# A change to a kernel

A Trainium2 kernel in raw Bass. Each change is traced through the code before it is run; then its result is given, and at the end why.

## The inputs

The reference program's inputs, by name, type and shape:

~~~text
x: float32 [32, 56, 128]
ctx_768: float32 [32, 1500, 96]
L0_attn_wq: float32 [128, 128]
L0_attn_wk: float32 [128, 128]
L0_attn_wv: float32 [128, 128]
L0_xattn_Wq: float32 [128, 128]
L0_xattn_bq: float32 [128]
L0_xattn_Wk: float32 [96, 128]
L0_xattn_bk: float32 [128]
L0_xattn_Wv: float32 [96, 128]
L0_xattn_bv: float32 [128]
L0_xattn_Wo: float32 [128, 128]
L0_xattn_bo: float32 [128]
L0_ffn_Wr: float32 [128, 8]
L0_ffn_W1: float32 [8, 128, 512]
L0_ffn_W2: float32 [8, 512, 128]
~~~

## The kernel

This version passes the check below. Parts that the changes do not touch are left out, as marked.

~~~python
import math
from contextlib import ExitStack
import concourse.bass as bass
from concourse import mybir
F32 = mybir.dt.float32
F32R = mybir.dt.float32r
I32 = mybir.dt.int32
ALU = mybir.AluOpType
ACT = mybir.ActivationFunctionType
AX = mybir.AxisListType
B, S, D = 32, 56, 128
NK, DC = 1500, 96
H, DH = 16, 8
NE, FF, TOPK = 8, 512, 2
CAP = max(math.ceil(B * S * TOPK * 1.25 / NE), 1)
EPS, CLAMP = 1e-5, 10000.0
TT = 2 * S
NT = B // 2
QT = 4
NQ = NT // QT
QC = QT * TT
CK = 125
NC = NK // CK
KB = 500
# ... lines 25 to 30 stand in the diff
NEG = -3.0e38
HQ = H * S
RG = HQ // 128
HG = H // 4
# ... lines 35 to 37 left out
VC = 4 * (V3 + V1)
PLAIN = 9000.0
ARENA = 19700
PRIME = 4
# ... lines 42 to 48 stand in the diff
    def sem(name):
        return stack.enter_context(nc.semaphore(name))
    with stack:
        psum = stack.enter_context(nc.psum_tensor("psum", [128, 8, 512], F32))
        bank = [psum[:, i, :] for i in range(8)]
        ident = sb("ident", [128, 128])
# ... lines 55 to 59 left out
        expert_rows = sb("expert_rows", [128, 128])
        before_rows = sb("before_rows", [128, 128])
        ones = sb("ones", [128, 128])
        minus_half = sb("minus_half", [128, QT])
# ... lines 64 to 69 left out
        WkA = sb("WkA", [DC + 1, 128])
        WvA = sb("WvA", [DC + 1, 128])
        WoP = sb("WoP", [128, SLOTS, 128])
        bo_row = sb("bo_row", [1, 128])
        Wr_sb = sb("Wr_sb", [128, NE])
        x1_all = sb("x1_all", [TT, NT, D])
# ... lines 76 to 84 stand in the diff
        four_heads = sb("four_heads", [DC, 4])
        sum_rows = sb("sum_rows", [128, 128])
        sum_row = sb("sum_row", [128, 1])
        arena = sb("arena", [128, ARENA])
        used = [0]
        whole = arena[:]
        def at(parts, *shape, place=None):
            n = math.prod(shape)
            o = used[0]
            used[0] += n
            place = whole if place is None else place
            assert used[0] <= place.shape[-1], used[0]
            v = place[0:parts, o:o + n]
            if len(shape) == 2:
                v = v.rearrange("p (a b) -> p a b", b=shape[1])
            elif len(shape) == 3:
                v = v.rearrange("p (a b c) -> p a b c", b=shape[1], c=shape[2])
            return v
        Qs_all = at(DC, HG, B * S)
        start = used[0]
        def quad_buffers(place):
            new = lambda *shape: at(*shape, place=place)
            return Quad(xq=new(TT, QT, D), xT=new(128, QC), u=new(128, QC), v=new(TT, QT, D), s=new(TT, QT, TT), e=new(TT, QT, TT),
                        aT=new(TT, QT, TT), nm=new(TT, QT), rs=new(TT, QT), ri=new(TT, QT), y=new(TT, QT, D), xn=new(TT, QT, D),
                        stats=new(TT, QT, 6), mv=new(TT, QT, 2), ve=new(TT, QT), rstd=new(TT, QT), pad=new(1, 1))
        first = quad_buffers(whole)
        after1 = used[0]
        used[0] = 0
# ... lines 113 to 119 stand in the diff
        P2 = [at(CK, HQ) for _ in range(2)]
        K_lo = at(128, NK)
        O_sb = at(128, SLOTS * S)
        R_sb = at(128, SLOTS * S)
        mx = at(128, RG, NB)
        used[0] = max(used[0], after1)
# ... lines 126 to 134 left out
        used[0] = start
# ... lines 136 to 156 left out
        used[0] = 0
        x2T = at(128, NT * TT)
        pr = at(TT, NT, NE)
# ... lines 160 to 165 left out
        gsel = at(TT, NE, NT)
        G = at(128, TT)
        gscr = at(128, TT)
        gtm = at(128, TT)
        eqm = at(128, TT)
        pref = at(128, TT)
        cand = at(128, 1)
        fac = at(128, 1)
# ... lines 174 to 181 stand in the diff
        flag_int = sb("flag_int", [1, 1], I32)
        zrow = sb("zrow", [128, TT])
        thr = sb("thr", [128, 1])
        stepv = sb("stepv", [128, 1])
        dve_step = sem("dve_step")
        clamp_step = sem("clamp_step")
        pool_step = sem("pool_step")
        consts = sem("consts")
        weights = sem("weights")
        w_ps = sem("w_ps"); w_ev = sem("w_ev")
        S1 = {n: sem("s1_" + n) for n in ("x0", "x1q", "s", "split", "xTp", "xT", "up", "u", "vp", "v", "sp", "max", "e", "a", "aTp", "aT", "op",
                                          "y", "ve", "rstd", "xn", "x1", "xnTp", "xnT", "qp", "q")}
# ... lines 194 to 205 stand in the diff
            with eng.Fori(1, B // 2 - 2) as i:
                for par in range(2):
                    period(i * 2 + par, par, i)
            for b in range(B - 4, B + 1):
                period(b, b % 2, b // 2)
        def pieces(c):
            if c < 6:
                return [(1, 9 + 2 * c), (1, 10 + 2 * c)]
# ... lines 214 to 219 stand in the diff
        @block.sync
        def _(sp):
            for t, src in ((w_sb["wq"], wq), (w_sb["wk"], wk), (w_sb["wv"], wv), (w_sb["xWq"], xWq), (w_sb["xWo"], xWo)):
                sp.dma_start(t[:], src).then_inc(weights, 16)
            sp.dma_start(bq_col[:], xbq.rearrange("(p a) -> p a", a=1)).then_inc(weights, 16)
            sp.dma_start(WkA[0:DC, :], xWk).then_inc(weights, 16)
            sp.dma_start(WkA[DC:DC + 1, :], xbk.rearrange("(a p) -> a p", a=1)).then_inc(weights, 16)
            sp.dma_start(WvA[0:DC, :], xWv).then_inc(weights, 16)
            sp.dma_start(WvA[DC:DC + 1, :], xbv.rearrange("(a p) -> a p", a=1)).then_inc(weights, 16)
            sp.dma_start(bo_row[:], xbo.rearrange("(a p) -> a p", a=1)).then_inc(weights, 16)
            sp.dma_start(Wr_sb[:], Wr).then_inc(weights, 16)
            for s_ in primed:
                sp.sem_inc(s_, PRIME)
            xv = x.rearrange("(n t b) s d -> n (b s) t d", t=QT, b=2)
            def load_tokens(n, h):
                sp.wait_ge(S1["y"], n - 1 + PRIME)
                sp.dma_start(quads1[h].xq, xv[bass.ds(n, 1), :, :, :].rearrange("a p t d -> (a p) t d")).then_inc(S1[X_OF[h]], 16)
# ... lines 237 to 249 left out
            def load_context(b):
                sp.dma_start(C2, cv[bass.ds(b, 1), :, :, :].rearrange("a p c d -> (a p) c d")).then_inc(D_["c"], 16)
            load_context(0)
            stack_queries(NQ // 2 - 1)
            def period(b, par, half):
                if has(b, 1):
# ... lines 256 to 258 left out
                    for q, part in ((2, K_lo), (0, K_hi[:, 1 - par]), (1, K_hi[:, 1 - par])):
                        for g in range(HG):
                            sp.dma_start(K_st[32 * q:32 * q + 32, 1 - par, g, :].bitcast(F32), part[32 * g:32 * g + 32, :].bitcast(F32))\
                              .then_inc(D_[f"{'klo' if q == 2 else 'khi'}{1 - par}"], 16)
# ... lines 263 to 265 left out
                if has(b, 1):
                    sp.wait_ge(F["mr"], b + 2 + PRIME)
                    last_row = Q_st[DC:DC + 1, 1 - par].rearrange("a g h q -> a (g h q)")
                    for j in range(RG):
                        sp.dma_start(last_row[:, 128 * j:128 * j + 128].bitcast(F32), max_row[j:j + 1, :].bitcast(F32)).then_inc(D_["mrow"], 16)
            periods(sp, period)
            sp.wait_ge(F["flag"], 1 + PRIME)
            clamped = sp.value_load(flag_int[0:1, 0:1], min_val=0, max_val=1)
# ... lines 274 to 292 stand in the diff
            n = [0]
            def step(ins):
                n[0] += 1
                ins.then_inc(pool_step, 1)
                pool.wait_ge(pool_step, n[0])
# ... lines 298 to 306 left out
            g.tensor_copy(perm[:, 3, :].rearrange("p (g c) -> p g c", c=32)[:, :, 1:V1],
                          ident[:, 96:128].rearrange("p (g c) -> p g c", c=DH)).then_inc(consts, 1)
# ... lines 309 to 342 left out
            with pool.Fori(0, NQ // 2) as i:
                for h in range(2):
# ... lines 345 to 347 left out
                    g.tensor_tensor(q.rstd, q.ve, minus_half[0:TT], ALU.pow).then_inc(S1["rstd"], 1)
            pool.wait_ge(S1["q"], NQ + PRIME)
            pool.wait_ge(D_["q"], 16 * 3 * HG * (NQ // 2))
            def period(b, par, half):
                if has(b, 2):
                    if not isinstance(b, int) or b >= 0:
                        pool.wait_ge(F["ap"], (b + 1) * AP_ + PRIME)
                    g.tensor_tensor(Q_bd[:, par], Qt_all[:, bass.ds((b + 2) * S, S)].unsqueeze(1).to_broadcast([128, H, S]),
                                    head_rows[:].unsqueeze(2).to_broadcast([128, H, S]), ALU.mult).then_inc(F["qa"], 1)
                if has(b, 1):
                    if not isinstance(b, int) or b >= 1:
                        pool.wait_ge(F["bp"], b * NC + PRIME)
                    g.tensor_tensor(Q_st[0:DC, 1 - par], Qs_all[:, :, bass.ds((b + 1) * S, S)].unsqueeze(2).to_broadcast([DC, HG, 4, S]),
                                    four_heads[:].unsqueeze(1).unsqueeze(3).to_broadcast([DC, HG, 4, S]), ALU.mult).then_inc(F["qs"], 1)
                if has(b, 2):
                    for n in range(NB):
                        pool.wait_ge(F["khi"], b * NB + (2 * NB + n + 1) + PRIME)
                        low = K_lo[:, n * KB:n * KB + KB]
                        g.tensor_tensor(low.bitcast(F32R), low, K_hi[:, par, n * KB:n * KB + KB].bitcast(F32), ALU.subtract).then_inc(F["klo"], 1)
            periods(pool, period)
            pool.wait_ge(F["flag"], 1 + PRIME)
            with pool.Fori(0, NQ // 2) as i:
                for h in range(2):
                    q = quads3[h]
# ... lines 372 to 380 stand in the diff
            with act.Fori(0, NQ // 2) as i:
                for h in range(2):
                    act.wait_ge(S1["xTp"], i * 2 + (h + 1) + PRIME)
                    a.copy(quads1[h].xT, bank[0][:, 0:QC]).then_inc(S1["xT"], 1)
                for h in range(2):
                    act.wait_ge(S1["up"], i * 2 + (h + 1) + PRIME)
                    a.copy(quads1[h].u, bank[1][:, 0:QC]).then_inc(S1["u"], 1)
                    act.wait_ge(S1["vp"], i * 2 + (h + 1) + PRIME)
                    a.copy(quads1[h].v, bank[2][0:TT, :].rearrange("p (t d) -> p t d", t=QT)).then_inc(S1["v"], 1)
                for h in range(2):
                    act.wait_ge(S1["max"], i * 2 + (h + 1) + PRIME)
                    a.activation(quads1[h].e, quads1[h].s, ACT.Exp).then_inc(S1["e"], 1)
                for h in range(2):
                    act.wait_ge(S1["aTp"], i * 2 + (h + 1) + PRIME)
                    a.copy(quads1[h].aT, bank[4][0:TT, 0:QC].rearrange("p (t k) -> p t k", t=QT)).then_inc(S1["aT"], 1)
                for h in range(2):
                    act.wait_ge(S1["xnTp"], i * 2 + (h + 1) + PRIME)
                    a.copy(quads1[h].xT, bank[6][:, 0:QC]).then_inc(S1["xnT"], 1)
                    act.wait_ge(S1["xn"], i * 2 + (h + 1) + PRIME)
                    a.copy(x1_all[:, bass.ts(i * 2 + h, QT), :], quads1[h].xn).then_inc(S1["x1"], 1)
            act.wait_ge(F["ready"], 2 + PRIME)
            def period(b, par, half):
                for c in range(NC):
# ... lines 404 to 432 left out
                    if c in V_SLOTS and has(b, 1):
# ... lines 434 to 437 left out
                        src = bank[7][0:CK, :].rearrange("p (c k) -> p c k", c=4)
# ... lines 439 to 441 left out
                        a.copy(one[:, :, :, 1:V1], src[:, :, 96:128].rearrange("p c (m r) -> p c m r", r=DH)).then_inc(F["v"], 1)
# ... lines 443 to 445 left out
            with act.If(clamped > 0), act.Fori(0, B) as i:
                for n in range(NB):
                    act.wait_ge(S2["cTp"], i + 1 + PRIME)
                    a.copy(ctxT[0:DC, n * KB:n * KB + KB], bank[n][0:DC, 0:KB]).then_inc(S2["cT"], 1)
                for n in range(NB):
                    act.wait_ge(S2["kp"], i + 1 + PRIME)
                    a.copy(KT[:, n * KB:n * KB + KB], bank[n][:, 0:KB]).then_inc(S2["k"], 1)
                for n in range(NB):
                    act.wait_ge(S2["vp"], i + 1 + PRIME)
                    a.copy(V[:, 4 * n:4 * n + 4, :], bank[3 + n][0:CK, :].rearrange("p (c d) -> p c d", c=4)).then_inc(S2["v"], 1)
                for j in range(G2):
                    act.wait_ge(S2["m"], i * G2 + j + 1 + PRIME)
                    act.wait_ge(S2["pTp"], i * G2 + j + PRIME)
                    a.activation(P[:], Sc[:], ACT.Exp, bias=negmax[:], accum_out=rowsum[:]).then_inc(S2["e"], 1)
                    for n in range(NB):
                        act.wait_ge(S2["pTp"], i * G2 + j + 1 + PRIME)
                        a.copy(PT[:, 4 * n:4 * n + 4, :], bank[3 + n][0:CK, 0:4 * TT].rearrange("p (c q) -> p c q", c=4)).then_inc(S2["pT"], 1)
                act.wait_ge(S2["otp"], i + 1 + PRIME)
                a.copy(OT[:], bank[7][:, 0:2 * S].rearrange("p (a q) -> p a q", a=2)).then_inc(S2["ot"], 1)
# ... lines 465 to 480 stand in the diff
            done = [0]
            def tie(base, sem_=dve_step):
                def step(ins):
                    done[0] += 1
# ... lines 485 to 496 stand in the diff
                for h, q in enumerate(quads):
                    v.memset(q.pad, 0.0)
                    for t in range(QT):
                        last = v.bn_aggr(q.mv[:, t, :], q.stats[:, t, :])
                    both(h, last)
                for h, q in enumerate(quads):
                    v.tensor_scalar(q.ve, q.mv[:, :, 1], EPS, None, ALU.add).then_inc(S_["ve"], 1)
# ... lines 504 to 510 stand in the diff
                    done[0] += 1
                    ins.then_inc(dve_step, 1)
                    if h == 1:
                        dve.wait_ge(dve_step, base + done[0])
                return both
# ... lines 516 to 525 left out
            with dve.Fori(0, NQ // 2) as i:
                done[0] = base0
                both = tie_both(i * K1)
                for h, q in enumerate(quads1):
                    dve.wait_ge(S1["sp"], i * 2 + (h + 1) + PRIME)
                    v.scalar_tensor_tensor(q.s, bank[3][0:TT, 0:QC].rearrange("p (t q) -> p t q", t=QT), float(D) ** -0.5,
                                           other_batch[:].unsqueeze(1).to_broadcast([TT, QT, TT]), ALU.mult, ALU.add).then_inc(S1["s"], 1)
# ... lines 533 to 535 left out
                for h, q in enumerate(quads1):
                    v.tensor_tensor(q.s, q.s, q.nm.unsqueeze(2).to_broadcast([TT, QT, TT]), ALU.subtract).then_inc(S1["max"], 1)
                for h, q in enumerate(quads1):
                    dve.wait_ge(S1["e"], i * 2 + (h + 1) + PRIME)
                    both(h, v.reduce_sum(q.rs, q.e, AX.X))
                for h, q in enumerate(quads1):
                    both(h, v.reciprocal(q.ri, q.rs))
                for h, q in enumerate(quads1):
# ... lines 544 to 550 stand in the diff
                for h in range(2):
                    dve.wait_ge(S1["q"], i * 2 + (h + 1) + PRIME)
                    both(h, v.tensor_scalar(Q_hi[:, bass.ts(i * 2 + h, QC)], Qt_all[:, bass.ts(i * 2 + h, QC)], 1.0, None, ALU.mult))
                for h in range(2):
                    cols = bass.ts(i * 2 + h, QC)
                    v.tensor_tensor(Q_lo[:, cols], Qt_all[:, cols], Q_hi[:, cols].bitcast(F32), ALU.subtract).then_inc(S1["split"], 1)
# ... lines 557 to 559 left out
            dve.wait_ge(S1["split"], NQ + PRIME)
# ... lines 561 to 618 left out
            with dve.If(clamped > 0):
# ... lines 620 to 625 left out
                with dve.Fori(0, B) as i:
# ... lines 627 to 632 left out
                    for j in range(G2):
# ... lines 634 to 636 left out
                        src = psum[0:TT, 0:NB, 0:KB]
# ... lines 638 to 647 left out
                        v.scalar_tensor_tensor(Om[:, 16 * j:16 * j + 16].rearrange("p (a d) -> p a d", a=2),
                                               bank[6][0:TT, 0:16].rearrange("p (a d) -> p a d", a=2), rinv[:],
                                               pair_rows[:].unsqueeze(2).to_broadcast([TT, 2, DH]), ALU.mult, ALU.mult).then_inc(S2["om"], 1)
                    dve.wait_ge(S2["osp"], i + 1 + PRIME)
                    v.tensor_scalar(OS_all[:, :, bass.ts(i, S)], bank[6][:, 0:SLOTS * S].rearrange("p (s q) -> p s q", s=SLOTS), 1.0, None, ALU.mult).then_inc(S2["os"], 1)
                    v.tensor_scalar(OM_all[:, :, bass.ds(i, 1)], bank[6][:, SLOTS * S:2 * SLOTS * S].rearrange("p (s q) -> p s q", s=SLOTS)[:, :, 0:1], 1.0 / NK,
                                    None, ALU.mult).then_inc(S2["os"], 1)
# ... lines 655 to 657 left out
                v.tensor_scalar(nan_mask[:], numbers[:], float(NK), None, ALU.is_lt).then_inc(S2["nanrow"], 1)
# ... lines 659 to 661 left out
                dve.wait_ge(S2["os"], 2 * B + PRIME)
                v.copy_predicated(OS_all[:].rearrange("p s (b q) -> p (s b) q", q=S), nan_int.unsqueeze(2).to_broadcast([128, SLOTS * B, S]),
                                  OM_all[:].rearrange("p s b -> p (s b)").unsqueeze(2).to_broadcast([128, SLOTS * B, S])).then_inc(S2["fix"], 1)
# ... lines 665 to 668 left out
            with dve.Fori(0, NQ // 2) as i:
                done[0] = base0
                both = tie_both(i * K3)
                for h in range(2):
                    dve.wait_ge(S3["op"], i * 2 + (h - 1) + PRIME)
# ... lines 674 to 680 stand in the diff
                assert done[0] - base0 == K3, done[0] - base0
            done[0] = base0 + (NQ // 2) * K3
            step = tie(0)
            def wide(t):
                return t[:].unsqueeze(2).to_broadcast([TT, NT, NE])
            dve.wait_ge(S4["lg"], 1 + PRIME)
            lg = bank[7][0:TT, 0:NT * NE].rearrange("p (t e) -> p t e", e=NE)
            step(v.reduce_max(m1[:], lg, AX.X))
            v.tensor_tensor(pr[:], lg, wide(m1), ALU.subtract).then_inc(S4["pr"], 1)
# ... lines 690 to 694 left out
            for k in range(TOPK):
# ... lines 696 to 703 left out
                else:
                    step(v.tensor_tensor(mask[:], mask[:], hot[:], ALU.add))
            step(v.tensor_scalar(pw[:], pr[:], 1.0, None, ALU.add))
            step(v.tensor_tensor(pw[:], pw[:], mask[:], ALU.mult))
            step(v.tensor_tensor(pr[:], pr[:], mask[:], ALU.mult))
# ... lines 709 to 778 stand in the diff
            mm = t_.matmul
            pe.wait_ge(weights, 16 * 12)
            pe.wait_ge(consts, 1)
            mm(bank[0][:, 0:128], w_sb["wq"][:], w_sb["wk"][:], start=True, stop=True)
            t_.transpose(bank[1][:, 0:128], w_sb["wv"][:], ident[:])
# ... lines 784 to 787 left out
            with pe.Fori(0, NQ // 2) as i:
# ... lines 789 to 795 left out
                for h, q in enumerate(quads1):
# ... lines 797 to 799 left out
                    mm(bank[1][:, 0:QC], qk[:], q.xT, start=True, stop=True).then_inc(S1["up"], 1)
# ... lines 801 to 826 left out
                for h, q in enumerate(quads1):
                    n = i * 2 + h
                    pe.wait_ge(S1["xn"], n + 1 + PRIME)
                    pe.wait_ge(S1["xnT"], n + PRIME)
# ... lines 831 to 833 left out
                for h, q in enumerate(quads1):
                    n = i * 2 + h
                    pe.wait_ge(S1["xnT"], n + 1 + PRIME)
                    pe.wait_ge(S1["x1"], n + 1 + PRIME)
                    pe.wait_ge(S1["q"], n + PRIME)
                    mm(bank[7][:, 0:QC], w_sb["xWq"][:], q.xT, start=True, stop=True).then_inc(S1["qp"], 1)
            pe.wait_ge(consts, 2)
            pe.wait_ge(S1["q"], NQ + PRIME)
            def period(b, par, half):
                for c in range(NC):
                    if has(b, 0):
                        if c == 0:
                            pe.wait_ge(D_[f"khi{par}"], (half + 1) * (16 * 2 * HG))
                            pe.wait_ge(D_[f"klo{par}"], (half + 1) * (16 * HG))
                            pe.wait_ge(D_["mrow"], (b + 1) * (16 * RG))
                            pe.wait_ge(F["qs"], b + 1 + PRIME)
                        if not (isinstance(b, int) and b == 0 and c < 2):
# ... lines 851 to 857 stand in the diff
                            pe.wait_ge(D_["c"], (b + 3) * 16)
                            if not isinstance(b, int) or b >= 0:
                                pe.wait_ge(F["v"], (b + 1) * NB + PRIME)
# ... lines 861 to 869 left out
                    if 3 <= c < 6 and has(b, 2):
# ... lines 871 to 875 left out
                        mm(bank[7][:, 0:KB], WkA[:], ctxT2[:, par, n * KB:n * KB + KB], start=True, stop=True).then_inc(F["kp"], 1)
# ... lines 877 to 921 left out
                    if has(b, ago):
# ... lines 923 to 928 left out
                        weights_, values = P2[k % 2], V2[(par + ago) % 2]
# ... lines 930 to 941 left out
            with pe.If(clamped > 0):
# ... lines 943 to 991 left out
                mm(bank[0][:, 0:1], ones[0:TT, :], nan_mask[:], start=True, stop=True).then_inc(S2["nanall"], 1)
            with pe.Fori(0, NQ // 2) as i:
                for h in range(2):
                    n = i * 2 + h
                    pe.wait_ge(S3["osq"], n + 1 + PRIME)
                    pe.wait_ge(S3["y"], n + PRIME)
# ... lines 998 to 1001 left out
                    last.then_inc(S3["op"], 1)
                for h, q in enumerate(quads3):
                    n = i * 2 + h
                    pe.wait_ge(S3["xn"], n + 1 + PRIME)
                    pe.wait_ge(S3["xnT"], n + PRIME)
                    for t in range(QT):
                        last = t_.transpose(bank[6][:, TT * t:TT * t + TT], q.xn[:, t, :], ident[0:TT, 0:TT])
                    last.then_inc(S3["xnTp"], 1)
            pe.wait_ge(S3["xnT"], NQ + PRIME)
            for t in range(NT):
# ... lines 1012 to 1045 stand in the diff
    return t[:].rearrange("p (n k) -> p n k", k=cols)
_INS = ["x", "ctx_768", "L0_attn_wq", "L0_attn_wk", "L0_attn_wv", "L0_xattn_Wq", "L0_xattn_bq", "L0_xattn_Wk",
        "L0_xattn_bk", "L0_xattn_Wv", "L0_xattn_bv", "L0_xattn_Wo", "L0_xattn_bo", "L0_ffn_Wr", "L0_ffn_W1", "L0_ffn_W2"]
def kernel(**inputs):
# ... lines 1050 to 1052 left out
    nc = bacc.Bacc("TRN2", target_bir_lowering=False, num_devices=1)
    arrays, args = {}, []
    for name in _INS:
        a = np.ascontiguousarray(inputs[name])
# ... lines 1057 to 1062 stand in the diff
~~~

## The check

Each version is built for the chip and then run in the instruction-level simulator with its race detector on. The run must end, and the outputs must be finite and agree with the reference within bounds. A version can fail by a data race, a semaphore race, a deadlock, NaN or inf, wrong values, a read of memory that it has not written, or a refusal by the build. The simulator fills memory that was never written with NaN and refuses most reads of bytes that still belong to an earlier tile.

## Change 1, to the kernel above

~~~diff
--- before.py
+++ after.py
@@ -25,6 +25,8 @@
 NB = NK // KB
 G2 = H // 2
 X_OF = ("x0", "x1q")
+UNITS = NE * NQ
+ROUNDS = 7 + 23 + 2
 V_SLOTS = (9, 10, 11)
 SLOTS = 4
 FC = FF // 128
@@ -42,7 +44,7 @@
 class Quad:
     def __init__(self, **buffers):
         self.__dict__.update(buffers)
-def decoder_kernel(nc, x, ctx_in, wq, wk, wv, xWq, xbq, xWk, xbk, xWv, xbv, xWo, xbo, Wr, W1, W2, out):
+def decoder_kernel(nc, gate_rows, x, ctx_in, wq, wk, wv, xWq, xbq, xWk, xbk, xWv, xbv, xWo, xbo, Wr, W1, W2, out):
     stack = ExitStack()
     def sb(name, shape, dt=F32):
         return stack.enter_context(nc.sbuf_tensor(name, shape, dt))
@@ -76,9 +78,8 @@
         x2_all = x1_all
         Qt_all = sb("Qt_all", [128, B * S])
         OS_all = sb("OS_all", [128, SLOTS, B * S])
-        hT = OS_all
         K_hi = sb("K_hi", [128, 2, NK], F32R)
-        K_st = sb("K_st", [DC + 1, 2, HG, NK], F32R)
+        K_st = sb("K_st", [128, 2, HG, NK], F32R)
         Q_st = sb("Q_st", [DC + 1, 2, HG, 4, S], F32R)
         Q_bd = sb("Q_bd", [128, 2, H, S], F32R)
         max_row = sb("max_row", [RG, 128], F32R)
@@ -113,7 +114,20 @@
         quads1 = [first, quad_buffers(OS_all[:].rearrange("p s n -> p (s n)"))]
         used[0] = after1
         quads3 = [first, quad_buffers(whole)]
+        in_place = used[0]
         OSq = [at(128, SLOTS, QC) for _ in range(2)]
+        used[0] = in_place
+        gates = [at(128, NQ, QC) for _ in range(2)]
+        used[0] = 0
+        results = at(128, UNITS // 2, QC, place=OS_all[:].rearrange("p s n -> p (s n)"))
+        y_sum = Qt_all[:].rearrange("p (q n) -> p q n", q=NQ)
+        x_hi = K_hi[:].rearrange("p a k -> p (a k)")[:, 0:B * S]
+        x_lo = Q_bd[:].rearrange("p a h q -> p (a h q)")
+        used[0] = 0
+        expert_place = K_st[:].rearrange("p a g k -> p (a g k)")
+        h_hi, h_lo = [[at(128, FC, QC, place=expert_place) for _ in range(2)] for _ in range(2)]
+        w1_hi, w1_lo = [[at(128, FF, place=expert_place) for _ in range(2)] for _ in range(2)]
+        w2_hi, w2_lo = [[at(128, FC, 128, place=expert_place) for _ in range(2)] for _ in range(2)]
         Q_hi = K_hi[:].rearrange("p a k -> p (a k)")[:, 0:B * S]
         Q_lo = Q_bd[:].rearrange("p a h q -> p (a h q)")
         used[0] = start
@@ -174,8 +188,6 @@
         cnt = at(128, 2)
         room = at(128, 1)
         Gs = at(128, TT)
-        gate = at(TT, NE, NT)
-        gate_e = at(TT, 2, NT)
         w1 = at(128, 2, FF)
         w2 = at(128, 2, FC, 128)
         assert used[0] <= start, used[0]
@@ -194,12 +206,15 @@
         S2 = {n: sem("s2_" + n) for n in ("c", "cTp", "cT", "kp", "k", "vp", "v", "qbd", "sp", "s", "m", "e", "pTp", "pT", "op", "om",
                                           "otp", "ot", "osp", "os", "nan", "nanrow", "nanall", "fix")}
         S3 = {n: sem("s3_" + n) for n in ("osq", "op", "y", "ve", "rstd", "xn", "xnTp", "xnT", "x2")}
-        S4 = {n: sem("s4_" + n) for n in ("lg", "pr", "e", "g", "gTp", "cnt", "tot", "eqc", "eqp", "gs", "gsTp", "gate", "w", "up", "h", "dn", "acc",
-                                          "ve", "rstd", "xn", "out")}
+        S4 = {n: sem("s4_" + n) for n in ("x_lo", "lg", "pr", "e", "g", "gTp", "cnt", "tot", "eqc", "eqp", "gs", "w_hi", "w_split", "up", "hi", "lo", "dn",
+                                          "y", "gated", "acc", "op", "y2", "ve", "rstd", "xn")}
+        W_ = [sem(f"w_{p}") for p in range(2)]
+        G_ = [sem(f"g_{p}") for p in range(2)]
+        g_out, out_done = sem("g_out"), sem("out_done")
         F = {n: sem("f_" + n) for n in ("cTp", "cT", "kp", "k", "khi", "klo", "vp", "v", "qa", "qs", "ap", "am", "mx", "ab", "m", "mTp", "mr",
                                         "bp", "e", "pv", "o", "rp", "r", "os", "chk", "ready", "bad", "sum", "flag")}
         D_ = {n: sem("d_" + n) for n in ("c", "khi0", "khi1", "klo0", "klo1", "mrow", "q")}
-        primed = [s_ for d in (S1, S2, S3, S4) for n, s_ in d.items() if n not in ("x0", "x1q", "c", "w", "out")] + list(F.values())
+        primed = [s_ for d in (S1, S2, S3, S4) for n, s_ in d.items() if n not in ("x0", "x1q", "c")] + list(F.values())
         def periods(eng, period):
             for b in range(-2, 2):
                 period(b, b % 2, b // 2)
@@ -214,6 +229,10 @@
             return [(2, n) for n in {6: (0,), 7: (1,), 8: (2, 3), 9: (4,), 10: (5, 6), 11: (7, 8)}[c]]
         def bank_of(n):
             return bank[(n + 1 if 1 <= n < 9 else n + 1 if n >= 9 else 0) % 2]
+        def experts_after(eng, unit):
+            with eng.Fori(0, NE // 4) as i:
+                for k in range(2 * NQ):
+                    unit(i * (2 * NQ) + (UNITS // 2 + k), k)
         def has(b, ahead):
             return not isinstance(b, int) or 0 <= b + ahead < B
         block = stack.enter_context(nc.Block())
@@ -274,19 +293,28 @@
             with sp.If(clamped > 0), sp.Fori(0, B) as i:
                 sp.wait_ge(S2["cTp"], i + PRIME)
                 sp.dma_start(C[:], cv[bass.ds(i, 1), :, :, :].rearrange("a p c d -> (a p) c d")).then_inc(S2["c"], 16)
-            sp.wait_ge(S3["osq"], 1 + PRIME)
-            w1v = W1.rearrange("(n e) d f -> n d e f", e=2)
-            w2v = W2.rearrange("(n e) (c p) d -> n p e c d", e=2, p=128)
-            with sp.Fori(0, NE // 2) as i:
-                sp.wait_ge(S4["dn"], i * (2 * NT) + PRIME)
-                sp.dma_start(w1[:], w1v[bass.ds(i, 1), :, :, :].rearrange("a p e f -> (a p) e f")).then_inc(S4["w"], 16)
-                for e in range(2):
-                    sp.dma_start(w2[:, e], w2v[bass.ds(i, 1), :, e].rearrange("a p c d -> (a p) c d")).then_inc(S4["w"], 16)
+            def load_weights(e, p):
+                sp.wait_ge(S4["w_split"], e - 1 + PRIME)
+                sp.dma_start(w1[:, p], W1[bass.ds(e, 1)].rearrange("a p f -> (a p) f")).then_inc(W_[p], 16)
+                sp.dma_start(w2[:, p], W2[bass.ds(e, 1)].rearrange("a (c p) d -> (a p) c d", p=128)).then_inc(W_[p], 16)
+            def load_gates(e, p):
+                if e >= 2:
+                    sp.wait_ge(S4["gated"], e * NQ - NQ + PRIME)
+                sp.dma_start(gates[p].rearrange("p q n -> p (q n)"), gate_rows[bass.ds(e, 1), :].to_broadcast([128, B * S])).then_inc(G_[p], 16)
+            for e in range(NE - 2):
+                load_weights(e, e % 2)
+            sp.wait_ge(S4["gs"], 1 + PRIME)
+            sp.dma_start(gate_rows.rearrange("e (t n) -> (e t) n", n=TT), Gs).then_inc(g_out, 16)
+            sp.wait_ge(g_out, 16)
+            for e in range(NE):
+                load_gates(e, e % 2)
+                if e in (1, 2):
+                    load_weights(NE - 3 + e, (NE - 3 + e) % 2)
             ov = out.rearrange("(n t b) s d -> n (b s) t d", t=QT, b=2)
-            for i in range(NQ):
-                sp.wait_ge(S4["xn"], i + 1 + PRIME)
-                sp.dma_start(ov[i], x2_all[:, QT * i:QT * i + QT, :]).then_inc(S4["out"], 16)
-            sp.wait_ge(S4["out"], 16 * NQ)
+            for n in range(NQ):
+                sp.wait_ge(S4["xn"], n + 1 + PRIME)
+                sp.dma_start(ov[n], x2_all[:, QT * n:QT * n + QT, :]).then_inc(out_done, 16)
+            sp.wait_ge(out_done, 16 * NQ)
         @block.gpsimd
         def _(pool):
             g = nc.gpsimd
@@ -372,9 +400,35 @@
                     pool.wait_ge(S3["ve"], i * 2 + (h + 1) + PRIME)
                     pool.wait_ge(S3["xn"], i * 2 + (h - 1) + PRIME)
                     g.tensor_tensor(q.rstd, q.ve, minus_half[0:TT], ALU.pow).then_inc(S3["rstd"], 1)
-            with pool.Fori(0, NQ) as i:
-                pool.wait_ge(S4["ve"], i + 1 + PRIME)
-                g.tensor_tensor(first.rstd, first.ve, minus_half[0:TT], ALU.pow).then_inc(S4["rstd"], 1)
+                for h in range(2):
+                    cols = bass.ts(i * 2 + h, QC)
+                    pool.wait_ge(S3["xnT"], i * 2 + (h + 1) + PRIME)
+                    g.tensor_tensor(x_lo[:, cols], x2T[:, cols], x_hi[:, cols].bitcast(F32), ALU.subtract).then_inc(S4["x_lo"], 1)
+            g.memset(y_sum, 0.0)
+            def split_weights(e, p, loads):
+                pool.wait_ge(W_[p], loads * 32)
+                if not isinstance(e, int) or e >= 2:
+                    pool.wait_ge(S4["dn"], e * NQ - NQ + PRIME)
+                g.tensor_tensor(w1_hi[p], w1[:, p], ones[:, 0:1].to_broadcast([128, FF]), ALU.mult)
+                g.tensor_tensor(w2_hi[p], w2[:, p], ones[:, 0:1].unsqueeze(2).to_broadcast([128, FC, 128]), ALU.mult).then_inc(S4["w_hi"], 1)
+                pool.wait_ge(S4["w_hi"], e + 1 + PRIME)
+                g.tensor_tensor(w1_lo[p], w1[:, p], w1_hi[p].bitcast(F32), ALU.subtract)
+                g.tensor_tensor(w2_lo[p], w2[:, p], w2_hi[p].bitcast(F32), ALU.subtract).then_inc(S4["w_split"], 1)
+            for e in range(NE // 2):
+                split_weights(e, e % 2, e // 2 + 1)
+            with pool.Fori(0, NE // 4) as i:
+                for k in range(4 * NQ):
+                    if k % (2 * NQ) == 0:
+                        split_weights(i * 2 + (NE // 2 + k // (2 * NQ)), k // (2 * NQ), i + (NE // 4 + 1))
+                    p = (k // NQ) % 2
+                    pool.wait_ge(G_[p], (i * 2 + (k // (2 * NQ) + 1)) * 16)
+                    pool.wait_ge(S4["y"], i * (4 * NQ) + (k + 1) + PRIME)
+                    g.tensor_tensor(results[:, k], results[:, k], gates[p][:, k % NQ], ALU.mult).then_inc(S4["gated"], 1)
+            for n in range(NQ):
+                q = quads3[n % 2]
+                pool.wait_ge(S4["ve"], n + 1 + PRIME)
+                pool.wait_ge(S4["xn"], n - 1 + PRIME)
+                g.tensor_tensor(q.rstd, q.ve, minus_half[0:TT], ALU.pow).then_inc(S4["rstd"], 1)
         @block.scalar
         def _(act):
             a = nc.scalar
@@ -465,16 +519,30 @@
             with act.Fori(0, NQ // 2) as i:
                 for h in range(2):
                     act.wait_ge(S3["xnTp"], i * 2 + (h + 1) + PRIME)
-                    a.copy(x2T[:, bass.ts(i * 2 + h, QC)], bank[6][:, 0:QC]).then_inc(S3["xnT"], 1)
+                    a.copy(x2T[:, bass.ts(i * 2 + h, QC)], bank[6][:, 0:QC])
+                    a.copy(x_hi[:, bass.ts(i * 2 + h, QC)], bank[6][:, 0:QC]).then_inc(S3["xnT"], 1)
             act.wait_ge(S4["pr"], 1 + PRIME)
             a.activation(pw[:], pr[:], ACT.Exp).then_inc(S4["e"], 1)
-            with act.Fori(0, NE // 2) as i:
-                for e in range(2):
-                    for f in range(FC):
-                        for q in range(NQ):
-                            k = (e * FC + f) * NQ + q
-                            act.wait_ge(S4["up"], i * (2 * FC * NQ) + k + 1 + PRIME)
-                            a.activation(hT[:, f, q * QC:q * QC + QC], bank[q][:, 0:QC], ACT.Relu).then_inc(S4["h"], 1)
+            def unit(u, k):
+                for f in range(FC):
+                    act.wait_ge(S4["up"], u * FC + (f + 1) + PRIME)
+                    act.wait_ge(S4["dn"], u - 1 + PRIME)
+                    a.activation(h_hi[k % 2][:, f], bank[f][:, 0:QC], ACT.Relu).then_inc(S4["hi"], 1)
+            def result(u, p, slot):
+                act.wait_ge(S4["dn"], u + 1 + PRIME)
+                if not isinstance(u, int) or u >= UNITS // 2:
+                    act.wait_ge(S4["acc"], u - (UNITS // 2 - 1) + PRIME)
+                a.activation(results[:, bass.ds(slot, 1)], bank[4 + p][:, 0:QC].unsqueeze(1), ACT.Copy).then_inc(S4["y"], 1)
+            for u in range(UNITS // 2):
+                unit(u, u)
+                if u:
+                    result(u - 1, (u - 1) % 2, u - 1)
+            with act.Fori(0, NE // 4) as i:
+                for k in range(2 * NQ):
+                    u = i * (2 * NQ) + (UNITS // 2 + k)
+                    unit(u, k)
+                    result(u - 1, (k - 1) % 2, i * (2 * NQ) + (k - 1) if k else i * (-2 * NQ) + (UNITS // 2 - 1))
+            result(UNITS - 1, 1, UNITS // 2 - 1)
         @block.vector
         def _(dve):
             v = nc.vector
@@ -485,12 +553,12 @@
                     ins.then_inc(sem_, 1)
                     dve.wait_ge(sem_, base + done[0])
                 return step
-            def norm(both, S_, i, quads, src, resid):
+            def norm(both, S_, i, quads, src, resid, dst=None, added="y"):
                 for h, q in enumerate(quads):
                     dve.wait_ge(S_["op"], i * 2 + (h + 1) + PRIME)
-                    v.tensor_tensor(q.y, src, resid(h), ALU.add).then_inc(S_["y"], 1)
+                    v.tensor_tensor(q.y, src(h), resid(h), ALU.add).then_inc(S_[added], 1)
                 for h, q in enumerate(quads):
-                    dve.wait_ge(S_["y"], i * 2 + (h + 1) + PRIME)
+                    dve.wait_ge(S_[added], i * 2 + (h + 1) + PRIME)
                     for t in range(QT):
                         last = v.bn_stats(q.stats[:, t, :], q.y[:, t, :])
                     both(h, last)
@@ -504,7 +572,7 @@
                 for h, q in enumerate(quads):
                     dve.wait_ge(S_["rstd"], i * 2 + (h + 1) + PRIME)
                     for t in range(QT):
-                        last = v.tensor_scalar(q.xn[:, t, :], q.y[:, t, :], q.mv[:, t, 0:1], q.rstd[:, t:t + 1], ALU.subtract, ALU.mult)
+                        last = v.tensor_scalar(dst(h, t) if dst else q.xn[:, t, :], q.y[:, t, :], q.mv[:, t, 0:1], q.rstd[:, t:t + 1], ALU.subtract, ALU.mult)
                     last.then_inc(S_["xn"], 1)
             def tie_both(base):
                 def both(h, ins):
@@ -544,7 +612,7 @@
                     both(h, v.tensor_tensor(q.e, q.e, causal[:].unsqueeze(1).to_broadcast([TT, QT, TT]), ALU.mult))
                 for h, q in enumerate(quads1):
                     v.tensor_tensor(q.s, q.e, q.ri.unsqueeze(2).to_broadcast([TT, QT, TT]), ALU.mult).then_inc(S1["a"], 1)
-                norm(both, S1, i, quads1, bank[5][0:TT, :].rearrange("p (t d) -> p t d", t=QT), lambda h: quads1[h].xq)
+                norm(both, S1, i, quads1, lambda h: bank[5][0:TT, :].rearrange("p (t d) -> p t d", t=QT), lambda h: quads1[h].xq)
                 for h in range(2):
                     dve.wait_ge(S1["qp"], i * 2 + (h + 1) + PRIME)
                     v.tensor_scalar(Qt_all[:, bass.ts(i * 2 + h, QC)], bank[7][:, 0:QC], DH ** -0.5, bq_col[:], ALU.mult, ALU.add).then_inc(S1["q"], 1)
@@ -674,7 +742,7 @@
                     v.tensor_scalar(OSq[h], OS_all[:, :, bass.ts(i * 2 + h, QC)], 1.0, None, ALU.mult).then_inc(S3["osq"], 1)
                 dve.wait_ge(S3["xnTp"], i * 2 + PRIME)
                 dve.wait_ge(S3["x2"], i * 2 + PRIME)
-                norm(both, S3, i, quads3, bank[5][0:TT, :].rearrange("p (t d) -> p t d", t=QT), lambda h: x1_all[:, bass.ts(i * 2 + h, QT), :])
+                norm(both, S3, i, quads3, lambda h: bank[5][0:TT, :].rearrange("p (t d) -> p t d", t=QT), lambda h: x1_all[:, bass.ts(i * 2 + h, QT), :])
                 for h, q in enumerate(quads3):
                     dve.wait_ge(S3["xn"], i * 2 + (h + 1) + PRIME)
                     v.tensor_scalar(x2_all[:, bass.ts(i * 2 + h, QT), :], q.xn, 1.0, None, ALU.mult).then_inc(S3["x2"], 1)
@@ -709,70 +777,62 @@
             step(v.scalar_tensor_tensor(flat(pr), flat(mask), 1.0, flat(pr), ALU.subtract, ALU.add))
             v.tensor_copy(gsel[:], pr[:].rearrange("p t e -> p e t")).then_inc(S4["g"], 1)
             dve.wait_ge(S4["gTp"], 1 + PRIME)
-            step(v.tensor_copy(G[:], bank[0][:, 0:TT]))
+            step(v.tensor_copy(G[:], bank[7][:, 0:TT]))
+            def low_part(u, k, f):
+                dve.wait_ge(S4["hi"], u * FC + (f + 1) + PRIME)
+                v.scalar_tensor_tensor(h_lo[k % 2][:, f], bank[f][:, 0:QC], 0.0, h_hi[k % 2][:, f].bitcast(F32), ALU.max, ALU.subtract)\
+                 .then_inc(S4["lo"], 1)
             rounds = [0]
-            def count(op, where, column):
-                v.tensor_scalar(gscr[:], G[:], where, 0.0, op, ALU.add, accum_out=cnt[:, column:column + 1]).then_inc(S4["cnt"], 1)
+            def count(op, where):
+                v.tensor_scalar(gscr[:], G[:], where, 0.0, op, ALU.add, accum_out=cnt[:, 0:1]).then_inc(S4["cnt"], 1)
+                for n in low_parts(rounds[0]):
+                    low_part(n // FC, n // FC, n % FC)
                 rounds[0] += 1
                 dve.wait_ge(S4["tot"], rounds[0] + PRIME)
-                return bank[1][:, 0:1]
+                return bank[6][:, 0:1]
             for s in (64, 32, 16, 8, 4, 2, 1):
                 step(v.tensor_scalar(cand[:], thr[:], 2.0 ** -(s - 1), None, ALU.mult))
-                tot = count(ALU.is_ge, cand[:], 0)
+                tot = count(ALU.is_ge, cand[:])
                 step(v.tensor_scalar(fac[:], tot, float(CAP), 2.0 ** -s, ALU.is_ge, ALU.max))
                 step(v.tensor_tensor(thr[:], thr[:], fac[:], ALU.mult))
             step(v.tensor_scalar(stepv[:], thr[:], 0.5, None, ALU.mult))
             for s in range(23):
                 step(v.tensor_tensor(cand[:], thr[:], stepv[:], ALU.add))
-                tot = count(ALU.is_ge, cand[:], 0)
+                tot = count(ALU.is_ge, cand[:])
                 step(v.tensor_scalar(fac[:], tot, float(CAP), None, ALU.is_ge))
                 step(v.scalar_tensor_tensor(thr[:], fac[:], stepv[:], thr[:], ALU.mult, ALU.add))
                 step(v.tensor_scalar(stepv[:], stepv[:], 0.5, None, ALU.mult))
-            tot = count(ALU.is_ge, 0.0, 0)
+            tot = count(ALU.is_ge, 0.0)
             step(v.tensor_scalar(fac[:], tot, float(CAP), None, ALU.is_ge))
             step(v.tensor_tensor(thr[:], thr[:], fac[:], ALU.mult))
-            tot = count(ALU.is_gt, thr[:], 0)
+            tot = count(ALU.is_gt, thr[:])
+            assert rounds[0] == ROUNDS
             step(v.tensor_scalar(room[:], tot, -1.0, float(CAP), ALU.mult, ALU.add))
             step(v.tensor_scalar(gtm[:], G[:], thr[:], None, ALU.is_gt))
             step(v.tensor_scalar(eqm[:], G[:], thr[:], None, ALU.is_equal))
             step(v.tensor_tensor_scan(pref[:], eqm[:], zrow[:], 0.0, ALU.add, ALU.add))
             v.tensor_copy(cnt[:, 1:2], pref[:, TT - 1:TT]).then_inc(S4["eqc"], 1)
             dve.wait_ge(S4["eqp"], 1 + PRIME)
-            step(v.tensor_tensor(room[:], room[:], bank[1][:, 0:1], ALU.subtract))
+            step(v.tensor_tensor(room[:], room[:], bank[6][:, 0:1], ALU.subtract))
             step(v.tensor_scalar(pref[:], pref[:], room[:], None, ALU.is_le))
             step(v.tensor_tensor(eqm[:], eqm[:], pref[:], ALU.mult))
             step(v.tensor_tensor(gtm[:], gtm[:], eqm[:], ALU.add))
             v.tensor_tensor(Gs[:], G[:], gtm[:], ALU.mult).then_inc(S4["gs"], 1)
-            dve.wait_ge(S4["gsTp"], 1 + PRIME)
-            v.tensor_copy(gate[:], bank[0][0:TT, 0:128].rearrange("p (e t) -> p e t", e=NE)).then_inc(S4["gate"], 1)
-            dve.wait_ge(S4["gate"], 1 + PRIME)
-            with dve.Fori(0, NE // 2) as i:
-                dve.wait_ge(S4["acc"], i * (2 * NT + 1) + PRIME)
-                v.tensor_scalar(gate_e[:], gate[:, bass.ts(i, 2), :], 1.0, None, ALU.mult).then_inc(S4["acc"], 1)
-                dve.wait_ge(S4["acc"], i * (2 * NT + 1) + 1 + PRIME)
-                for e in range(2):
-                    for t in range(NT):
-                        k = e * NT + t
-                        dve.wait_ge(S4["dn"], i * (2 * NT) + k + 1 + PRIME)
-                        v.scalar_tensor_tensor(x2_all[:, t, :], bank[4 + k % 4][0:TT, 0:D], gate_e[:, e, t:t + 1], x2_all[:, t, :],
-                                               ALU.mult, ALU.add).then_inc(S4["acc"], 1)
-                        if e == 0 and t == NT - 1:
-                            dve.wait_ge(S4["acc"], i * (2 * NT + 1) + 1 + NT + PRIME)
-            dve.wait_ge(S4["acc"], (NE // 2) * (2 * NT + 1) + PRIME)
-            for i in range(NQ):
-                q = slice(QT * i, QT * i + QT)
-                for t in range(QT):
-                    step(v.bn_stats(first.stats[:, t, :], x2_all[:, QT * i + t, :]))
-                for t in range(QT):
-                    step(v.bn_aggr(first.mv[:, t, :], first.stats[:, t, :]))
-                v.tensor_scalar(first.ve[:], first.mv[:, :, 1], EPS, None, ALU.add).then_inc(S4["ve"], 1)
-                dve.wait_ge(S4["rstd"], i + 1 + PRIME)
-                for t in range(QT):
-                    xt = x2_all[:, QT * i + t, :]
-                    ins = v.tensor_scalar(xt, xt, first.mv[:, t, 0:1], first.rstd[:, t:t + 1], ALU.subtract, ALU.mult)
-                    if t < QT - 1:
-                        step(ins)
-                ins.then_inc(S4["xn"], 1)
+            for n in range(low_parts(ROUNDS - 1).stop, FC * UNITS // 2):
+                low_part(n // FC, n // FC, n % FC)
+            def unit(u, k):
+                for f in range(FC):
+                    low_part(u, k, f)
+                for a2 in range(2):
+                    n = u * 2 + (a2 - UNITS)
+                    dve.wait_ge(S4["gated"], n + 1 + PRIME)
+                    dve.wait_ge(S4["acc"], n - (NQ - 1) + PRIME)
+                    q = (2 * k + a2) % NQ
+                    v.tensor_tensor(y_sum[:, q], y_sum[:, q], results[:, 2 * k + a2], ALU.add).then_inc(S4["acc"], 1)
+            experts_after(dve, unit)
+            for i in range(NQ // 2):
+                norm(tie_both(0), S4, i, quads3, lambda h: bank[2 * i + h][0:TT, :].rearrange("p (t d) -> p t d", t=QT),
+                     lambda h: x2_all[:, QT * (2 * i + h):QT * (2 * i + h) + QT, :], lambda h, t: x2_all[:, QT * (2 * i + h) + t, :], "y2")
         @block.tensor
         def _(pe):
             t_ = nc.tensor
@@ -851,7 +911,7 @@
                             pe.wait_ge(F["e"], b * NC + (c - 1) + PRIME)
                         for g in range(HG):
                             last = mm(bank[2 + 2 * (c % 2) + g // 2][0:CK, 4 * S * (g % 2):4 * S * (g % 2) + 4 * S],
-                                      K_st[:, par, g, c * CK:c * CK + CK], Q_st[:, par, g].rearrange("p h q -> p (h q)"), start=True, stop=True)
+                                      K_st[0:DC + 1, par, g, c * CK:c * CK + CK], Q_st[:, par, g].rearrange("p h q -> p (h q)"), start=True, stop=True)
                         last.then_inc(F["bp"], 1)
                     if c < 3 and has(b, 2):
                         if c == 0:
@@ -1012,34 +1072,56 @@
                 last = mm(bank[7][0:TT, NE * t:NE * t + NE], x2T[:, TT * t:TT * t + TT], Wr_sb[:], start=True, stop=True)
             last.then_inc(S4["lg"], 1)
             pe.wait_ge(S4["g"], 1 + PRIME)
-            t_.transpose(bank[0][:, 0:TT], gsel[:].rearrange("p e t -> p (e t)"), ident[0:TT, 0:TT]).then_inc(S4["gTp"], 1)
-            for r in range(7 + 23 + 2):
-                pe.wait_ge(S4["cnt"], r + 1 + PRIME)
-                mm(bank[1][:, 0:1], expert_rows[:], cnt[:, 0:1], start=True, stop=True).then_inc(S4["tot"], 1)
-            pe.wait_ge(S4["eqc"], 1 + PRIME)
-            mm(bank[1][:, 0:1], before_rows[:], cnt[:, 1:2], start=True, stop=True).then_inc(S4["eqp"], 1)
-            pe.wait_ge(S4["gs"], 1 + PRIME)
-            t_.transpose(bank[0][0:TT, 0:128], Gs[:], ident[:]).then_inc(S4["gsTp"], 1)
-            pe.wait_ge(S4["gate"], 1 + PRIME)
-            with pe.Fori(0, NE // 2) as i:
-                pe.wait_ge(S4["w"], (i + 1) * 48)
-                for e in range(2):
+            t_.transpose(bank[7][:, 0:TT], gsel[:].rearrange("p e t -> p (e t)"), ident[0:TT, 0:TT]).then_inc(S4["gTp"], 1)
+            def up(u, k, f, p):
+                if k % NQ == 0 and f == 0:
+                    pe.wait_ge(S4["w_split"], p[1] + 1 + PRIME)
+                pe.wait_ge(S4["lo"], u * FC + (f - 3) + PRIME)
+                cols = slice(QC * (k % NQ), QC * (k % NQ) + QC)
+                w_cols = slice(128 * f, 128 * f + 128)
+                mm(bank[f][:, 0:QC], w1_hi[p[0]][:, w_cols], x_hi[:, cols], start=True, stop=False)
+                mm(bank[f][:, 0:QC], w1_hi[p[0]][:, w_cols], x_lo[:, cols], start=False, stop=False)
+                mm(bank[f][:, 0:QC], w1_lo[p[0]][:, w_cols], x_hi[:, cols], start=False, stop=True).then_inc(S4["up"], 1)
+            def down(u, k, f, p):
+                if f == 0:
+                    pe.wait_ge(S4["y"], u - 1 + PRIME)
+                pe.wait_ge(S4["lo"], u * FC + (f + 1) + PRIME)
+                dst = bank[4 + k % 2][:, 0:QC]
+                mm(dst, w2_hi[p][:, f], h_hi[k % 2][:, f], start=(f == 0), stop=False)
+                mm(dst, w2_hi[p][:, f], h_lo[k % 2][:, f], start=False, stop=False)
+                last = mm(dst, w2_lo[p][:, f], h_hi[k % 2][:, f], start=False, stop=(f == FC - 1))
+                if f == FC - 1:
+                    last.then_inc(S4["dn"], 1)
+            pe.wait_ge(S4["x_lo"], NQ + PRIME)
+            rounds = 0
+            for u in range(UNITS // 2):
+                for f in range(FC):
+                    while rounds < ROUNDS and low_parts(rounds).stop <= u * FC + f:
+                        pe.wait_ge(S4["cnt"], rounds + 1 + PRIME)
+                        mm(bank[6][:, 0:1], expert_rows[:], cnt[:, 0:1], start=True, stop=True).then_inc(S4["tot"], 1)
+                        rounds += 1
+                    up(u, u, f, ((u // NQ) % 2, u // NQ))
+                    if u:
+                        down(u - 1, u - 1, f, ((u - 1) // NQ) % 2)
+                    if rounds == ROUNDS and u * FC + f == low_parts(ROUNDS - 1).stop + 3:
+                        pe.wait_ge(S4["eqc"], 1 + PRIME)
+                        mm(bank[6][:, 0:1], before_rows[:], cnt[:, 1:2], start=True, stop=True).then_inc(S4["eqp"], 1)
+            with pe.Fori(0, NE // 4) as i:
+                for k in range(2 * NQ):
+                    u = i * (2 * NQ) + (UNITS // 2 + k)
                     for f in range(FC):
-                        for q in range(NQ):
-                            k = (e * FC + f) * NQ + q
-                            if k >= NQ:
-                                pe.wait_ge(S4["h"], i * (2 * FC * NQ) + k - NQ + 1 + PRIME)
-                            mm(bank[q][:, 0:QC], w1[:, e, 128 * f:128 * f + 128], x2T[:, QC * q:QC * q + QC], start=True, stop=True).then_inc(S4["up"], 1)
-                    pe.wait_ge(S4["h"], i * (2 * FC * NQ) + (e + 1) * FC * NQ + PRIME)
-                    for t in range(NT):
-                        k = e * NT + t
-                        if k >= 4:
-                            pe.wait_ge(S4["acc"], i * (2 * NT + 1) + 1 + k - 3 + PRIME)
-                        else:
-                            pe.wait_ge(S4["acc"], i * (2 * NT + 1) + PRIME)
-                        for f in range(FC):
-                            last = mm(bank[4 + k % 4][0:TT, 0:D], hT[:, f, TT * t:TT * t + TT], w2[:, e, f, :], start=(f == 0), stop=(f == FC - 1))
-                        last.then_inc(S4["dn"], 1)
+                        up(u, k, f, (k // NQ, i * 2 + (NE // 2 + k // NQ)))
+                        down(u - 1, k - 1, f, ((k - 1) // NQ) % 2)
+            for f in range(FC):
+                down(UNITS - 1, UNITS - 1, f, 1)
+            for n in range(NQ):
+                pe.wait_ge(S4["acc"], UNITS - NQ + n + 1 + PRIME)
+                for t in range(QT):
+                    last = t_.transpose(bank[n][0:TT, D * t:D * t + D], y_sum[:, n, TT * t:TT * t + TT], ident[:])
+                last.then_inc(S4["op"], 1)
+def low_parts(r):
+    per = (52, ROUNDS)
+    return range(r * per[0] // per[1], (r + 1) * per[0] // per[1])
 def flat(t):
     return t[:].rearrange("p t e -> p (t e)")
 def view3(t, cols):
@@ -1057,6 +1139,7 @@
         arrays[f"in_{name}"] = a
         args.append(nc.dram_tensor(f"in_{name}", a.shape, mybir.dt.from_np(a.dtype), kind="ExternalInput").ap())
     out = nc.dram_tensor("out", (B, S, D), F32, kind="ExternalOutput").ap()
-    decoder_kernel(nc, *args, out)
+    gate_rows = nc.dram_tensor("gate_rows", (NE, B * S), F32, kind="Internal").ap()
+    decoder_kernel(nc, gate_rows, *args, out)
     r = run_bass_kernel_spmd(nc, [arrays], core_ids=[0])
     return r.results[0]["out"]
~~~

### Trace

1. The diff, hunk by hunk.
- UNITS=32 and ROUNDS=32 are added. A DRAM tensor `gate_rows` [8,1792] joins the arguments.
- `hT` goes and `K_st` grows to 128 rows.
- New views: `gates` over OSq, `results` over OS_all, `y_sum` over Qt_all, `x_hi` over K_hi, `x_lo` over Q_bd, and h/w1/w2 hi and lo over K_st.
- `gate` and `gate_e` go. The S4 names change, W_, G_, g_out and out_done are added, and `primed` is adjusted.
- SP has new weight and gate loads, its output stores now increment `out_done`, and the osq wait is removed.
- Pool computes x_lo, a memset, the weight splits, gating and the final rstd.
- ACT writes x_hi, h_hi and results.
- `norm` gains `dst` and `added`. DVE interleaves low parts with the counts, then adds into y_sum.
- PE gains `up`/`down` on banks 0-3 and 4-5, counts on bank 6, G on bank 7, and final transposes on banks 0-3.

2. Sizes. K_st holds 2*4*1500=12000. The h views take 4*1792=7168, w1 takes 2048 and w2 takes 2048, for 11264. `results` is 16*448=7168, equal to OS_all. x_lo is 1792, equal to Q_bd. `gates` is 3584, equal to OSq. All fit, and the per-partition allocation does not grow.

3. Does dropping `sp.wait_ge(S3["osq"]...)` let the weight DMA hit live bytes? w1 and w2 lie below `start`, over Qs_all. SP has waited `F["flag"]`. The printed readers of Qs_all are Pool's Q_st builds, which PE waits for through `F["qs"]`. The clamped buffers are placed after `used[0] = start`. Some of those lines are left out; nothing printed conflicts.

4. Old users of the reused bytes. x_hi is written by ACT after `S3["xnTp"]`, which follows PE's period work. x_lo waits for xnT. The first result write follows dn, hence DVE's low parts, hence its OSq copies. Pool's K_st writes follow xnT of NQ. Every printed chain is ordered.

5. Weights. `load_weights(e)` waits for w_split e-1, so e=2 needs split 0 done, and e=5 needs splits 0..3. Pool's split 2 waits for dn 4 and split 3 for dn 8, which means the expert two back is finished. In the loop e = 4+2i at k=0 and 5+2i at k=8. The load counts are i+3, giving 96 then 128, which equals e//2+1 loads. The two DMAs of a load total 32, and the next pair on that W_ starts only after a split that follows Pool's wait. There is no early pass.

6. Units. `up(u,f)` waits for lo 4u+f-3, so the earlier tenant of bank f has been read. `low_part` waits for hi, so ACT and DVE do not share bank f at once. ACT's h_hi write waits for dn u-1, so unit u-2 is consumed. `down` waits for y u-1, so its bank 4/5 is free. Since `start=(f == 0)` occurs once per bank in each group, no open group loses its bits, which suits the Trainium skill's "PSUM — Partial Sum Buffer".

7. Do counts and low parts block each other?
- Round 0 has low part 0, and PE answers before up number 1.
- Middle round 15 has parts 24 and 25 (15*52//32=24, 16*52//32=26), and PE answers before up 26, with ups 24 and 25 issued.
- The last round stops at 52.
- eqp follows up 55, which needs lo 52: parts 0..51, all done by the DVE before eqc. down(12,3) also needs 52.
- Up 56 needs 53, given after gs.
- No cycle. Bank 6 is read in a step before the next cnt.

8. SP around gs. Loads 0..5 need only splits 0..3, hence dn 8. PE reaches unit 13 with experts 0..3 loaded, so gs can arrive. Then come gates 0 and 1, and load 6 (split 4, before any gating). Gates 2 wait for gated 4. Load 7 needs split 5, placed at k=8 after gated 8, which needs only gates 0 and 1. Gates 3 need gated 8 and are first read at k=12. It advances.

9. Gating. Unit n uses slot n%16 and gates of expert n//4, with G_ count e//2+1; at i=1,k=8, e=6 gives (2+1+1)*16=64, right. Gs rows are (e t), matching `"e (t n) -> (e t) n"`. g_out is awaited before the broadcast reads.

10. Result slots. At i=0,k=0 unit 15 goes to slot 15; at i=1,k=0 unit 23 goes to -8+15=7; then unit 24 to slot 8. Unit 23 waits for acc 8, so entry 7 has been added. In `down` k-1=-1 gives h index 1, bank 5 and weight parity 1, all right for units 15 and 23.

11. End of the unit loop. DVE unit u adds n=2(u-16) and the next; unit 16 adds 0,1 and unit 31 adds 30,31. Entry 31 needs result(31), which needs lo 128, issued before the adds. acc n-3 orders y_sum[q] against add n-4. Split 7 follows gated 23, whose y 24 comes in ACT's unit 24, while PE needs expert 7 only at 28. No cycle. The Pool memset precedes every gated increment.

12. Final norm. PE waits for acc 29+n and writes bank n, whose low parts are done. `tie_both(0)` continues `done[0]` from base 0. Pool's rstd waits for xn n-1. Is q.y at i=1 overwritten while i=0's `tensor_scalar` reads it? Both are DVE instructions, with no printed wait between the read and the write that covers the read. The Trainium skill, "VectorE: DVE Perf Modes", says that the next op does not start until the pipe empties, and warns only of read-after-write. ScalarE and VectorE queues are strict FIFO. A later writer therefore does not overtake the read, though a strict checker could object. This is the residual risk.

13. Operands. Pool touches only SBUF. `low_part` has one PSUM input. Rounded F32R outputs feed F32R matmuls. `K_st[0:DC + 1...]` keeps the old contraction. The w2 load splits c and p with `a` of size 1, as the context load does.

14. Forecast: no certain fault was found. The riskiest new access is the reuse of `results` by ACT, closed by `act.wait_ge(S4["acc"], u - (UNITS // 2 - 1) + PRIME)`. The DVE rewrite of q.y in step 12 and the omitted lines leave some doubt. A pass is the likelier end.

Verdict before the run: it passes the check (chance of passing: 72 in 100).

### Result

The version failed with a data race.

~~~text
RaceCondition: Single-core race (core 0)
WRITE(arena) without proper synchronization with prior op READ(arena) which is DVE instruction #1479, but this WRITE is only synchronized with DVE instructions through #1478.
Prior Instruction I-4642 : DVE TensorScalarPtr wait:S[s4_rstd]>=5 out=[dt.float32@x1_all_set:[[2048, 112], [1, 128]]] in=[dt.float32@arena_set+10444:[[19700, 112], [1, 128]], dt.float32@arena_set+11492:[[19700, 112], [1, 1]], dt.float32@arena_set+11504:[[19700, 112], [1, 1]]] op0=AluOpType.subtract reverse0=False op1=AluOpType.mult reverse1=False apply_transpose=False is_tensor_scalar_addr=False is_scalar_tensor_tensor=False is_tensor_tensor_scan=False negate_second_output=False 
Current Instruction I-4652 : DVE TensorTensor wait:S[s4_op]>=7 out=[dt.float32@arena_set+10444:[[19700, 112], [1, 512]]] in=[dt.float32@psum_set+1024:[[4096, 112], [1, 512]], dt.float32@x1_all_set+1024:[[2048, 112], [1, 512]]] op=AluOpType.add  update:S[s4_y2]++1
~~~

## Trying a fix

Step 12 found and dismissed this: I-4642 (`s4_rstd`>=5, DVE #1479) reads `quads3[0].y` at 10444 in pass 0; I-4652 (`s4_op`>=7) rewrites it in pass 1, synchronized through #1478. One `S4["xn"]` wait must cover `y` and `mv` of both quads; queue order does not.

~~~diff
--- before.py
+++ after.py
@@ -832,4 +832,5 @@
             experts_after(dve, unit)
             for i in range(NQ // 2):
+                dve.wait_ge(S4["xn"], 2 * i + PRIME)
                 norm(tie_both(0), S4, i, quads3, lambda h: bank[2 * i + h][0:TT, :].rearrange("p (t d) -> p t d", t=QT),
                      lambda h: x2_all[:, QT * (2 * i + h):QT * (2 * i + h) + QT, :], lambda h, t: x2_all[:, QT * (2 * i + h) + t, :], "y2")
~~~

Pass 0 waits for the primed 4. Pass 1 waits for 6, reached when both quads of pass 0 have finished their normalizing reads, all issued earlier by the DVE. Thus `y` and `mv` are free and no cycle arises. Later `S4["xn"]` increments follow the wait. No space changes. The remaining doubt is a fault hidden behind this race: the output DMAs or the numerical comparison. Chance of passing: 88 in 100.

The patched version passed the check.

The pass confirms that the added wait closes the reported race, with no second fault behind it in the check; it was not run on a chip. It cures the fault for the check with a real order. It does not show that "must cover `y` and `mv`" holds: `mv` is rewritten after pass 1's `y2` and tie waits. The first quad's add now waits for both quads, although the race on its `y` needs only its own quad's `S4["xn"]` increment.

## Why change 1 failed

The deciding rule comes from the message: between two DVE compute instructions such as these, a rewrite needs an observed completion of the earlier read. Before the change the final section normalised `x2_all` in place and rewrote no `q.y`.

A chip is likely unharmed (not run). The Trainium skill, "PSUM — Partial Sum Buffer", calls the VectorE queue strict FIFO. At least one DVE instruction lies between each quad's last read and its rewrite, four for `first`.

On a chip. Only the checker objects to this; by the code and the pages no harm to the result on a chip follows (not run).

The trace in hindsight. Step 12 saw "no printed wait between the read and the write", and even that a strict checker could object, but still forecast a pass because the queues are strict FIFO. That answers for the chip, not for the check, whose race detector wanted an observed completion. The step also quoted the pipeline drain as a general order, though the same skill page says that a next op that is not held starts earlier.

The printed code showed the difference. In the S3 use, `dve.wait_ge(S3["xn"], i * 2 + (h + 1) + PRIME)` precedes the copy into `x2_all`, so `q.y` is free before the next trip. The S4 use writes `x2_all` directly through `dst` and has neither that copy nor that wait; the patched version puts the order back with one wait ahead of `norm`. Step 14 ranked the reuse of `results` as the riskiest access, although an `acc` wait guards it.

To carry over. When a new use of a shared helper writes to its destination directly and does without a copy that another use makes, check whether the wait before that copy also ordered the next rewrite of the helper's scratch buffers. Under this race detector, same-engine program order did not replace that wait.
